# A change to a kernel

A Trainium2 kernel in Tile. Each change is traced through the code before it is run; then its result is given, and at the end why.

## The inputs

From the reference program:

~~~python
kernel_name = 'mk_gps_d2_gnn_r16_2b2e33'
~~~

The reference program's inputs, by name, type and shape:

~~~text
x: float32 [3125, 256]
src: int32 [100000]
dst: int32 [100000]
edge_attr_64: float32 [100000, 64]
L0_gnn_Wq: float32 [256, 256]
L0_gnn_Wk: float32 [256, 256]
L0_gnn_Wv: float32 [256, 256]
L0_gnn_W1: float32 [64, 256]
L0_gnn_b1: float32 [256]
L0_gnn_W2: float32 [256, 8]
L0_gnn_b2: float32 [8]
L0_gnn_Wo: float32 [256, 256]
L0_gnn_bo: float32 [256]
L0_mix_w_qkv: float32 [256, 768]
L0_mix_b_qkv: float32 [768]
L0_mix_kln_g: float32 [32]
L0_mix_kln_b: float32 [32]
L0_mix_vln_g: float32 [32]
L0_mix_vln_b: float32 [32]
L0_mix_w1: float32 [256, 256]
L0_mix_b1: float32 [256]
L0_mix_w2: float32 [256, 256]
L0_mix_b2: float32 [256]
L0_ffn_gate_w: float32 [256, 8]
L0_ffn_gate_b: float32 [8]
L0_ffn_w1: float32 [8, 256, 1024]
L0_ffn_b1: float32 [8, 1024]
L0_ffn_w2: float32 [8, 1024, 256]
L0_ffn_b2: float32 [8, 256]
L1_gnn_W1: float32 [256, 256]
L1_gnn_W2: float32 [256, 256]
L1_gnn_b: float32 [256]
L1_mix_Wqkv: float32 [768, 256]
L1_mix_ln1_g: float32 [256]
L1_mix_ln1_b: float32 [256]
L1_mix_W1: float32 [256, 256]
L1_mix_b1: float32 [256]
L1_mix_W2: float32 [256, 256]
L1_mix_b2: float32 [256]
L1_mix_ln2_g: float32 [256]
L1_mix_ln2_b: float32 [256]
L1_ffn_attention_mask: float32 [8, 1, 1, 256]
L1_ffn_wr: float32 [256, 1]
L1_ffn_br: float32 [1]
L1_ffn_w1: float32 [256, 1024]
L1_ffn_b1: float32 [1024]
L1_ffn_w2: float32 [1024, 256]
L1_ffn_b2: float32 [256]
~~~

## The kernel

This version passes the check below. Parts that the changes do not touch are left out, as marked.

~~~python
import math
from contextlib import ExitStack
import concourse.bass as bass
import concourse.tile as tile
from concourse import mybir
from concourse._compat import with_exitstack
F32 = mybir.dt.float32
BF16 = mybir.dt.bfloat16
I32 = mybir.dt.int32
AF = mybir.ActivationFunctionType
ALU = mybir.AluOpType
AX = mybir.AxisListType
PSUM = bass.MemoryType.PSUM
N, E, D, H, FE = 3125, 100000, 256, 8, 64
HD = D // H
P, T = 125, 25
ET = E // P
G = 8
HI, LO = 49, 64
# ... lines 20 to 26 left out
NE, FF = 8, 1024
CAP = math.ceil(1.25 * N / NE)
KSEL = N // 2 - 1
NG, NR, KB = 40, 4, 5
GT = NR * KB
RUN = KB * P
W, WG = 32, 128
# ... lines 34 to 37 left out
NCW = -(-N // (2 * CW)) * 2
CT = 3
CE = CT * 128
CB = 400
LOWEST = 1.0e-20
def indirect(idx):
    return bass.IndirectOffsetOnAxis(ap=idx, axis=0)
def rows_of(ap, parts):
    n = 1
    for s in ap.shape:
        n *= s
    return bass.AP(tensor=ap.tensor, offset=ap.offset, ap=[[0, parts], [1, n]])
@with_exitstack
def kernel_body(ctx: ExitStack, tc: tile.TileContext, a, out):
    nc = tc.nc
    def dram(name, shape, dt=F32):
        return nc.dram_tensor(name, shape, dt, kind="Internal").ap()
    kv_tab = dram("kv_tab", (N, 2 * D))
    rec_tab = dram("rec_tab", (NREC, ROW))
    blk_tab = rec_tab.rearrange("(b r) c -> b (r c)", r=G)
    node_tab = dram("node_tab", (3, HI * LO))
# ... lines 59 to 66 stand in the diff
    o_tab = dram("o_tab", (N + WG, D + 1))
    ec_tab = dram("ec_tab", (E + CE, 2))
    first_tab = dram("first_tab", (E // T,))
    win_tab = dram("win_tab", (128, 2 * CT * NCW * 2), BF16)
    const = ctx.enter_context(tc.tile_pool(name="const", bufs=1))
    keep = ctx.enter_context(tc.tile_pool(name="keep", bufs=1))
    turn = [0]
    def evac(o, i, scale=1.0):
        turn[0] ^= 1
        if turn[0]:
            nc.vector.tensor_scalar_mul(o, i, scale) if scale != 1.0 else nc.vector.tensor_copy(o, i)
        else:
            nc.scalar.activation(o, i, AF.Copy, scale=scale)
    def col(t, shape):
        return t[:, :, None].to_broadcast(shape)
    def row(t, shape):
        return t[:, None, :].to_broadcast(shape)
    jp = const.tile([128, 128], I32, name="jp")
    nc.gpsimd.iota(jp, pattern=[[1, 128]], base=0, channel_multiplier=-1)
    ident = const.tile([128, 128], F32, name="ident")
    nc.vector.tensor_scalar(ident, jp, 0.0, None, op0=ALU.is_equal)
    identb = const.tile([128, 128], BF16, name="identb")
    nc.vector.tensor_scalar(identb, jp, 0.0, None, op0=ALU.is_equal)
    upper = const.tile([128, 128], F32, name="upper")
    nc.vector.tensor_scalar(upper, jp, 0.0, None, op0=ALU.is_gt)
    lower = const.tile([128, 128], F32, name="lower")
    nc.vector.tensor_scalar(lower, jp, 0.0, None, op0=ALU.is_lt)
    iota = const.tile([128, LO], F32, name="iota")
    nc.gpsimd.iota(iota, pattern=[[1, LO]], base=0, channel_multiplier=0,
                   allow_small_or_imprecise_dtypes=True)
    iotaw = const.tile([128, WG], F32, name="iotaw")
    nc.gpsimd.iota(iotaw, pattern=[[1, WG]], base=0, channel_multiplier=0,
                   allow_small_or_imprecise_dtypes=True)
    iotap = const.tile([128, 1], F32, name="iotap")
    nc.gpsimd.iota(iotap, pattern=[[0, 1]], base=0, channel_multiplier=1,
                   allow_small_or_imprecise_dtypes=True)
    ones = const.tile([128, 1], F32, name="ones")
    nc.vector.memset(ones, 1.0)
# ... lines 105 to 108 left out
    for h in range(4):
        s = slice(h * HD, (h + 1) * HD)
        nc.vector.memset(headmask[s, s], 1.0)
    X = keep.tile([P, T, D], F32, name="X")
    xv = a["x"].rearrange("(p t) d -> p t d", t=T)
    for g in range(5):
        nc.sync.dma_start(X[:, 5 * g:5 * g + 5, :], xv[:, 5 * g:5 * g + 5, :])
# ... lines 116 to 120 left out
    trip = keep.tile([1, 1], I32, name="trip")
    flag = keep.tile([1, 1], I32, name="flag")
    def load(pool, src, shape, name):
        t = pool.tile(shape, F32, name=name)
        nc.sync.dma_start(t, src)
        return t
    def load_w(pool, src, name):
        c = src.shape[0] // 128
        t = pool.tile([128, c, src.shape[1]], F32, name=name)
        nc.sync.dma_start(t, src.rearrange("(c p) n -> p c n", p=128))
        return t
    def load_row(pool, src, name, parts=P):
        n = 1
        for s in src.shape:
            n *= s
        t = pool.tile([parts, n], F32, name=name)
        nc.sync.dma_start(t, rows_of(src, parts))
        return t
    def rstd(o, var, scale=1.0):
        nc.scalar.activation(o, var, AF.Sqrt, bias=eps5[:o.shape[0]], scale=scale)
        nc.vector.reciprocal(o, o)
    def one_hots(dst, values, codes):
        n, m = dst.shape[1:]
        nc.vector.tensor_tensor(dst.rearrange("p n (m o) -> p n m o", o=2),
                                values.rearrange("p (u m o) -> p u m o", u=1, o=2).to_broadcast([dst.shape[0], n, m // 2, 2]),
                                codes.rearrange("p n (u o) -> p n u o", u=1).to_broadcast([dst.shape[0], n, m // 2, 2]),
                                ALU.is_equal)
    def layernorm(pool, dst, src, name):
        mv = pool.tile([P, T, 2], F32, name=name + "_mv")
        rs = pool.tile([P, T], F32, name=name + "_rs")
        st = pool.tile([P, T, 6], F32, name=name + "_st")
        for g in range(5):
            r = range(5 * g, 5 * g + 5)
            for t in r:
                nc.vector.bn_stats(st[:, t, :], src[:, t, :])
                nc.vector.bn_aggr(mv[:, t, :], st[:, t, :])
            rstd(rs[:, 5 * g:5 * g + 5], mv[:, 5 * g:5 * g + 5, 1])
            for t in r:
                nc.vector.tensor_scalar(dst[:, t, :], src[:, t, :], mv[:, t, 0:1], rs[:, t:t + 1],
                                        op0=ALU.subtract, op1=ALU.mult)
    def ln_tile(pool, dst, src, gamma, beta):
        st = pool.tile([P, 6], F32, name="lt_st")
        mv = pool.tile([P, 2], F32, name="lt_mv")
        rs = pool.tile([P, 1], F32, name="lt_rs")
        nc.vector.bn_stats(st, src)
        nc.vector.bn_aggr(mv, st)
        rstd(rs, mv[:, 1:2])
        nc.vector.tensor_scalar(dst, src, mv[:, 0:1], rs, op0=ALU.subtract, op1=ALU.mult)
        nc.gpsimd.tensor_mul(dst, dst, gamma)
        nc.gpsimd.tensor_add(dst, dst, beta)
    def transpose_tokens(psum, dst, src):
        for t in range(0, T, 2):
            nt = min(2, T - t)
            ps = psum.tile([128, 2, 2, P], F32, name="tr", bufs=2)
            for k in range(2):
                for i in range(nt):
                    nc.tensor.transpose(ps[:, k, i, :], src[:, t + i, k * 128:(k + 1) * 128], ident[:P, :P])
            evac(dst[:, :, t:t + nt, :], ps[:, :, :nt, :])
    def transpose_one(psum, dst, src):
        ps = psum.tile([128, 2, P], F32, name="tr", bufs=2)
        for k in range(2):
            nc.tensor.transpose(ps[:, k, :], src[:, k * 128:(k + 1) * 128], ident[:P, :P])
        evac(dst, ps)
    def mm(o, pairs):
        for i, (l, r) in enumerate(pairs):
            nc.tensor.matmul(o, l, r, start=i == 0, stop=i == len(pairs) - 1)
    BLOCKS = [(t, min(4, T - t)) for t in range(0, T, 4)]
    srcs = keep.tile([P, NG * GT], I32, name="srcs")
# ... lines 189 to 197 left out
    with tc.tile_pool(name="c1", bufs=1) as c1, tc.tile_pool(name="pc", bufs=2, space=PSUM) as pc:
        RP, RA = NG * NR // 2, 2 * KB
        flat = "(p j) -> p j"
        sr = c1.tile([RP, 2 * RUN], I32, name="sr")
        nc.sync.dma_start(sr, a["src"].rearrange(flat, p=RP))
        dr = c1.tile([RP, 2 * RUN], I32, name="dr")
        nc.sync.dma_start(dr, a["dst"].rearrange(flat, p=RP))
        nxt = c1.tile([RP, 2 * RUN], I32, name="nxt")
        nc.vector.memset(nxt, N)
        after = a["dst"][1:]
# ... lines 208 to 212 left out
        nc.vector.tensor_reduce(bad[:RP], nxt, AX.X, ALU.max)
# ... lines 214 to 227 left out
                ps = pc.tile([P, KB, RP], F32, name="ps")
# ... lines 229 to 264 left out
    with tc.tile_pool(name="c2", bufs=1) as c2, tc.tile_pool(name="pd", bufs=2, space=PSUM) as pd:
# ... lines 266 to 287 left out
        nc.vector.scalar_tensor_tensor(m, r, float(CW), m, op0=ALU.mult, op1=ALU.add)
# ... lines 289 to 298 left out
        junk = c2.tile([128, E // T], BF16, name="fjunk")
        flat_tab = ec_tab.rearrange("e (c o) -> (e c) o", o=1)
        for k0 in range(0, NCW, 128):
# ... lines 302 to 310 left out
            nc.gpsimd.indirect_dma_start(out=we[:nk].rearrange("p e c -> p (e c)"), out_offset=None, in_=flat_tab,
                                         in_offset=indirect(at[:nk, 0:1]))
# ... lines 313 to 318 left out
        nc.gpsimd.iota(wi, pattern=[[1, NCW]], base=0, channel_multiplier=0, allow_small_or_imprecise_dtypes=True)
        nc.vector.tensor_scalar_mul(wi, wi, -256.0)
        nc.vector.tensor_add(ecs, ecs, row(wi, [128, CT, NCW]))
        lo, hi = (c2.tile([128, CT * NCW], F32, name=n) for n in ("in_lo", "in_hi"))
# ... lines 323 to 325 left out
        nc.vector.scalar_tensor_tensor(lo, lo, 1.0, hi, op0=ALU.mult, op1=ALU.mult, accum_out=inside)
        ps = pd.tile([128, CT, 128], F32, name="wps")
# ... lines 328 to 334 left out
    with tc.tile_pool(name="a1", bufs=1) as a1, tc.tile_pool(name="a2", bufs=2) as a2, \
            tc.tile_pool(name="pa", bufs=1, space=PSUM) as pa:
        xn = a1.tile([P, T, D], F32, name="xn")
# ... lines 338 to 347 left out
            ps = pa.tile([128, 512], F32, name="mm", bufs=2)
# ... lines 349 to 352 left out
            ps = pa.tile([128, 512], F32, name="mm", bufs=2)
# ... lines 354 to 363 left out
        for part, n in (("hi", HI), ("lo", LO)):
            iotas[part] = a1.tile([P, 2 * -(-n // 2)], BF16, name="iota_" + part)
            nc.gpsimd.iota(iotas[part], pattern=[[1, 2 * -(-n // 2)]], base=0, channel_multiplier=0,
                           allow_small_or_imprecise_dtypes=True)
        digits = {}
        digit = a1.tile([P, NG * GT], I32, name="digit")
        for part, op, by in (("hi", ALU.logical_shift_right, 6), ("lo", ALU.bitwise_and, LO - 1)):
            nc.vector.tensor_single_scalar(digit, srcs, by, op=op)
            digits[part] = a1.tile([P, NG * GT, 2], BF16, name="s" + part)
# ... lines 373 to 375 left out
        for j in range(0, NG * GT, G):
            ohs = []
            for part, n in (("hi", HI), ("lo", LO)):
                ohs.append(a2.tile([P, G, 2 * -(-n // 2)], BF16, name="oh_" + part))
# ... lines 380 to 398 left out
        for t in range(T):
            ps = pa.tile([128, 512], F32, name="mm", bufs=2)
# ... lines 401 to 407 left out
            sq = a2.tile([P, 16, HD], F32, name="sq")
# ... lines 409 to 424 left out
        w1 = load_w(a1, a["L0_mix_w1"], "w1")
        w2 = load_w(a1, a["L0_mix_w2"], "w2")
        b1 = load(a1, a["L0_mix_b1"], [128, 2], "b1")
        b2 = load_row(a1, a["L0_mix_b2"], "b2")
        for t0, nt in BLOCKS:
            n = nt * P
            xb = [xT[:, k, t0:t0 + nt, :] for k in range(2)]
            qb = a2.tile([128, 2, 4 * P], F32, name="qb")
            for c in range(2):
                ps = pa.tile([128, 512], F32, name="mm", bufs=2)
# ... lines 435 to 438 left out
                ps = pa.tile([128, 512], F32, name="mm", bufs=2)
                mm(ps[:, :n], [(kvm[:, c, :], qb[:, c, :n])])
                nc.vector.tensor_add(rb[:, c, :n], ps[:, :n], xb[c].rearrange("d t p -> d (t p)"))
            hb = a2.tile([128, 2, 4 * P], F32, name="hb")
            for c in range(2):
                ps = pa.tile([128, 512], F32, name="mm", bufs=2)
# ... lines 445 to 448 left out
                ps = pa.tile([128, 512], F32, name="mm", bufs=2)
# ... lines 450 to 473 left out
        ps = psum.tile([128, 512], F32, name="tr", bufs=2)
        then(nc.tensor.matmul(ps[:, :n], m, u, start=True, stop=True))
        return ps[:, :n]
    with tc.tile_pool(name="l1", bufs=1) as l1, tc.tile_pool(name="l2", bufs=2) as l2, \
            tc.tile_pool(name="pl", bufs=1, space=PSUM) as pl:
# ... lines 479 to 500 left out
        before = [None]
        def pe(x):
            if before[0] is not None:
                tc.add_manual_dep(x.ins, before[0], NOSYNC, reason="order of matmuls")
# ... lines 505 to 512 left out
                tps = pl.tile([128, 4, 128], F32, name="tr", bufs=2)
# ... lines 514 to 544 left out
                biases[g] = l2.tile([P, NR, KB, H], F32, name="bias")
            tps = pl.tile([128, 4, 128], F32, name="tr", bufs=2)
# ... lines 547 to 615 left out
            tps = pl.tile([128, 512], F32, name="tr", bufs=2)
# ... lines 617 to 621 left out
            tps = pl.tile([128, 512], F32, name="tr", bufs=2)
# ... lines 623 to 639 left out
                cps = pl.tile([128, 512], F32, name="tr", bufs=2)
# ... lines 641 to 660 left out
            low = l2.tile([WG, H], F32, name="low")
# ... lines 662 to 674 left out
        tps = pl.tile([128, 512], F32, name="tr", bufs=2)
# ... lines 676 to 688 left out
    with tc.If(nc.values_load(flag[0:1, 0:1], min_val=0, max_val=1)):
        with tc.tile_pool(name="qp", bufs=1) as qp:
            Q = qp.tile([P, T, D], F32, name="Q")
            with tc.tile_pool(name="q3p", bufs=1) as q3p:
# ... lines 693 to 697 left out
            with tc.tile_pool(name="ed", bufs=1) as ed:
# ... lines 699 to 708 left out
                digits = {}
# ... lines 710 to 719 left out
                def onehots(pool, which, j, n):
# ... lines 721 to 723 left out
                    lo = pool.tile([P, n, LO], BF16, name="oh_lo")
                    nc.vector.tensor_tensor(lo, col(digits[which + "lo"][:, j:j + n], [P, n, LO]),
                                            row(iota[:P, :], [P, n, LO]), ALU.is_equal)
                    return hi, lo
                first_base = ed.tile([HI, LO], F32, name="first_base")
                with tc.tile_pool(name="b1", bufs=1) as b1, tc.tile_pool(name="b2", bufs=2) as b2, \
                        tc.tile_pool(name="pb", bufs=1, space=PSUM) as pb:
                    counts = {w: pb.tile([HI, LO], F32, name="count_" + w) for w in "d"}
                    for j in range(0, ET, G):
                        for w in "d":
                            hi, lo = onehots(b2, w, j, G)
# ... lines 735 to 747 left out
                    ps = pb.tile([128, 2, 2, P], F32, name="tr", bufs=2)
# ... lines 749 to 754 left out
                    ps = pb.tile([128, 512], F32, name="mm", bufs=2)
# ... lines 756 to 761 left out
                    ps = pb.tile([128, 2, 2, P], F32, name="tr", bufs=2)
# ... lines 763 to 774 left out
                with tc.tile_pool(name="e1", bufs=1) as e1, tc.tile_pool(name="e2", bufs=2) as e2, \
                        tc.tile_pool(name="e3", bufs=3) as e3, tc.tile_pool(name="pe", bufs=1, space=PSUM) as pe:
# ... lines 777 to 783 left out
                    base = e3.tile([HI, G, LO], F32, name="base")
                    nc.vector.tensor_copy(base[:, 0, :], first_base)
                    junk = e1.tile([P, P], BF16, name="junk")
                    for j in range(0, ET, G):
                        ef = e3.tile([P, G, FE], F32, name="ef")
                        nc.sync.dma_start(ef, efv[:, j:j + G, :])
                        hi, lo = onehots(e2, "d", j, G)
# ... lines 791 to 796 left out
                            nxt = e3.tile([HI, G, LO], F32, name="base")
# ... lines 798 to 806 left out
                        if j + G < ET:
                            base = nxt
# ... lines 809 to 812 left out
                        rank = e2.tile([P, G], F32, name="rank")
                        for i0 in range(0, G, 4):
                            rps = pe.tile([128, 4, P], F32, name="tr", bufs=2)
# ... lines 816 to 818 left out
                            for i in range(4):
                                q = i0 + i
                                nc.vector.scalar_tensor_tensor(junk, rps[:P, i, :], dstv[:, j + q:j + q + 1],
                                                               lower[:P, :P], op0=ALU.is_equal, op1=ALU.mult,
                                                               accum_out=rank[:, q:q + 1])
                        place = e2.tile([P, G], I32, name="place")
                        nc.vector.tensor_add(place, at, rank)
                        tps = pe.tile([128, 4, P], F32, name="tr", bufs=2)
# ... lines 827 to 849 left out
            with tc.tile_pool(name="y1", bufs=1) as l1, tc.tile_pool(name="y2", bufs=2) as l2, \
                    tc.tile_pool(name="y3", bufs=3) as l3, tc.tile_pool(name="py", bufs=2, space=PSUM) as pl:
# ... lines 852 to 864 left out
                with tc.For_i(0, n, 1):
                    bi = block_indices(l2, step)
                    nc.vector.tensor_scalar_add(step, step, 1.0)
                    for t in range(T):
                        rec = l3.tile([P, G, ROW], F32, name="rec")
                        nc.gpsimd.indirect_dma_start(out=rec.rearrange("p g c -> p (g c)"), out_offset=None, in_=blk_tab,
                                                     in_offset=indirect(bi[:, t:t + 1]))
# ... lines 872 to 874 left out
                        for s in range(G):
                            nc.gpsimd.indirect_dma_start(out=kv[:, s, :], out_offset=None, in_=kv_tab,
                                                         in_offset=indirect(si[:, s:s + 1]), bounds_check=N - 1,
                                                         oob_is_err=False)
# ... lines 879 to 902 left out
                        ps = pl.tile([P, D], F32, name="ps")
# ... lines 904 to 911 left out
                for t in range(T):
                    o = l2.tile([P, D + 1], F32, name="o")
                    nc.vector.tensor_tensor(o[:, :D].rearrange("p (h d) -> p h d", d=HD),
                                            acc[:, t, :].rearrange("p (h d) -> p h d", d=HD),
                                            col(den[:, t, :], [P, H, HD]), ALU.mult)
                    nc.vector.tensor_copy(o[:, D:], hasin[:, t:t + 1])
                    nc.sync.dma_start(orows[:, t, :], o)
    with tc.tile_pool(name="u1", bufs=1) as u1, tc.tile_pool(name="u2", bufs=2) as u2, \
            tc.tile_pool(name="pu", bufs=2, space=PSUM) as pu:
        wo = load_w(u1, a["L0_gnn_Wo"], "wo")
        bo = load_row(u1, a["L0_gnn_bo"], "bo")
        orows = o_tab[:N].rearrange("(p t) c -> p t c", t=T)
        for g in range(5):
# ... lines 925 to 927 left out
            for i in range(5):
# ... lines 929 to 931 left out
                ps = pu.tile([P, D], F32, name="ps")
# ... lines 933 to 935 left out
                nc.gpsimd.tensor_add(X[:, t, :], X[:, t, :], o)
    with tc.tile_pool(name="f1", bufs=1) as f1, tc.tile_pool(name="f2", bufs=2) as f2, \
            tc.tile_pool(name="pf", bufs=2, space=PSUM) as pf:
        zero = f1.tile([128, 1956], F32, name="zero")
# ... lines 940 to 943 left out
        gw = load_w(f1, a["L0_ffn_gate_w"], "gw")
        gbias = load_row(f1, a["L0_ffn_gate_b"], "gbias")
        b1 = load(f1, a["L0_ffn_b1"], [128, NE, 8], "fb1")
        b2 = f1.tile([128, NE, D], F32, name="fb2")
        nc.sync.dma_start(b2.rearrange("p e d -> p (e d)"), rows_of(a["L0_ffn_b2"], 128))
        wts = {}
        def load_expert(e):
            w1 = f2.tile([128, 2, FF], F32, name="w1")
            nc.sync.dma_start(w1, a["L0_ffn_w1"][e].rearrange("(c p) n -> p c n", p=128))
            w2 = f2.tile([128, 8, D], F32, name="w2")
            nc.sync.dma_start(w2, a["L0_ffn_w2"][e].rearrange("(c p) n -> p c n", p=128))
            wts[e] = w1, w2
        load_expert(0)
        load_expert(1)
        xn = f1.tile([P, T, D], F32, name="xn")
        layernorm(f1, xn, X, "ln1")
        lg = f1.tile([P, T, NE], F32, name="lg")
        for t in range(T):
            xt = f2.tile([128, 2, P], F32, name="xt")
            transpose_one(pf, xt, xn[:, t, :])
            ps = pf.tile([128, 512], F32, name="mm", bufs=2)
# ... lines 965 to 967 left out
        r1 = f1.tile([P, T], F32, name="r1")
        nc.vector.tensor_reduce(r1, lg, AX.X, ALU.max)
        nc.vector.tensor_sub(lg, lg, col(r1, S3))
        nc.scalar.activation(lg, lg, AF.Exp)
        nc.vector.tensor_reduce(r1, lg, AX.X, ALU.add)
        nc.vector.reciprocal(r1, r1)
        nc.vector.tensor_mul(lg, lg, col(r1, S3))
        prob = f1.tile([P, T], F32, name="prob")
        nc.vector.tensor_reduce(prob, lg, AX.X, ALU.max)
        one = f1.tile(S3, F32, name="one")
        nc.vector.tensor_tensor(one, lg, col(prob, S3), ALU.is_equal)
        nc.vector.tensor_scalar(one, one, -float(NE), float(NE), op0=ALU.mult, op1=ALU.add)
        nc.vector.tensor_add(one, one, row(iota[:P, :NE], S3))
        expert = f1.tile([P, T], F32, name="expert")
        nc.vector.tensor_reduce(expert, one, AX.X, ALU.min)
        nc.vector.tensor_tensor(one, row(iota[:P, :NE], S3), col(expert, S3), ALU.is_equal)
        cum = f1.tile(S3, F32, name="cum")
        nc.vector.tensor_copy(cum[:, 0, :], one[:, 0, :])
        for t in range(1, T):
            nc.vector.tensor_add(cum[:, t, :], cum[:, t - 1, :], one[:, t, :])
        ps = pf.tile([128, 512], F32, name="mm", bufs=2)
        mm(ps[:P, :NE], [(upper[:P, :P], cum[:, T - 1, :])])
        before = f1.tile([P, NE], F32, name="before")
        nc.vector.tensor_copy(before, ps[:P, :NE])
        nc.vector.tensor_add(cum, cum, row(before, S3))
        nc.vector.tensor_mul(cum, cum, one)
        pos = f1.tile([P, T], F32, name="pos")
        nc.vector.tensor_reduce(pos, cum, AX.X, ALU.add)
        nc.vector.tensor_scalar_add(pos, pos, -1.0)
        kept = f1.tile([P, T], F32, name="kept")
        nc.vector.tensor_scalar(kept, pos, float(CAP), None, op0=ALU.is_lt)
        weight = f1.tile([P, T], F32, name="weight")
        nc.vector.tensor_mul(weight, prob, kept)
        slot = f1.tile([P, T], F32, name="slot")
        nc.vector.tensor_scalar_mul(slot, expert, float(CAP))
        gi = f1.tile([P, T], I32, name="gi")
        nc.vector.scalar_tensor_tensor(gi, pos, float(CAP - 1), slot, op0=ALU.min, op1=ALU.add)
        nc.vector.tensor_add(slot, slot, pos)
        nc.vector.tensor_scalar(kept, kept, -SKIP, SKIP, op0=ALU.mult, op1=ALU.add)
        pi = f1.tile([P, T], I32, name="pi")
        nc.vector.tensor_add(pi, slot, kept)
        for t in range(T):
            s = nc.gpsimd.indirect_dma_start(out=moe_in, out_offset=indirect(pi[:, t:t + 1]), in_=xn[:, t, :],
                                             in_offset=None, bounds_check=NE * CAP - 1, oob_is_err=False)
            tc.declare_no_dep(s.ins, group="slots", reason="each token has its own slot")
            tc.add_to_no_dep_group("slots", s.ins)
        SUB = [(0, 123), (123, 123), (246, 123), (369, 120)]
        for e in range(NE):
            w1, w2 = wts.pop(e)
            bt = f2.tile([128, 2, CAP], F32, name="bt")
            pss = [pf.tile([128, 512], F32, name="tr", bufs=2) for _ in range(2)]
            for s0, ns in SUB:
                xe = f2.tile([128, D], F32, name="xe", bufs=4)
                nc.sync.dma_start(xe[:ns], moe_in[e * CAP + s0:e * CAP + s0 + ns, :])
                for k in range(2):
                    nc.tensor.transpose(pss[k][:, s0:s0 + ns], xe[:ns, k * 128:(k + 1) * 128], ident[:ns, :ns])
            for k in range(2):
                evac(bt[:, k, :], pss[k][:, :CAP])
            hT = f2.tile([128, 8, CAP], F32, name="hT")
            for f in range(8):
                ps = pf.tile([128, 512], F32, name="mm", bufs=2)
                mm(ps[:, :CAP], [(w1[:, k, f * 128:(f + 1) * 128], bt[:, k, :]) for k in range(2)])
                nc.scalar.activation(hT[:, f, :], ps[:, :CAP], AF.Relu, bias=b1[:, e, f:f + 1])
            for s0, ns in SUB:
                ps = pf.tile([128, 512], F32, name="mm", bufs=2)
                mm(ps[:ns, :D], [(hT[:, f, s0:s0 + ns], w2[:, f, :]) for f in range(8)])
                y = f2.tile([128, D], F32, name="y", bufs=4)
                nc.vector.tensor_add(y[:ns], ps[:ns, :D], b2[:ns, e, :])
                nc.scalar.dma_start(moe_out[e * CAP + s0:e * CAP + s0 + ns, :], y[:ns])
            if e + 2 < NE:
                load_expert(e + 2)
        big = f1.tile([P, 5, D], F32, name="big")
        nc.gpsimd.memset(big, 10000.0)
        nbig = f1.tile([P, 5, D], F32, name="nbig")
        nc.gpsimd.memset(nbig, -10000.0)
        for g in range(5):
            y = f2.tile([P, 5, D], F32, name="yg")
            for i in range(5):
                t = 5 * g + i
                nc.gpsimd.indirect_dma_start(out=y[:, i, :], out_offset=None, in_=moe_out,
                                             in_offset=indirect(gi[:, t:t + 1]))
                nc.vector.tensor_scalar(y[:, i, :], y[:, i, :], weight[:, t:t + 1], None, op0=ALU.mult)
            r = f2.tile([P, 5, D], F32, name="yr")
            nc.gpsimd.memset(r, 0.0)
            ok = f2.tile([P, 5, D], I32, name="ok")
            nc.vector.tensor_tensor(ok, y, y, ALU.is_equal)
            nc.vector.copy_predicated(r, ok, y)
            nc.vector.tensor_scalar(ok, y, FLT_MAX, None, op0=ALU.is_gt)
            nc.vector.copy_predicated(r, ok, big)
            nc.vector.tensor_scalar(ok, y, -FLT_MAX, None, op0=ALU.is_lt)
            nc.vector.copy_predicated(r, ok, nbig)
            s = X[:, 5 * g:5 * g + 5, :]
            nc.vector.tensor_add(s, s, r)
    with tc.tile_pool(name="g1", bufs=1) as g1:
        xn = g1.tile([P, T, D], F32, name="xn")
        layernorm(g1, xn, X, "ln2")
        rod = g1.tile([P, T], F32, name="rod")
# ... lines 1065 to 1071 stand in the diff
            win_rows = win_tab.rearrange("p (c j o) -> p c j o", c=2, o=2)
            values = m1.tile([128, T * CW], BF16, name="values")
            nc.gpsimd.iota(values, pattern=[[1, T * CW]], base=0, channel_multiplier=0,
                           allow_small_or_imprecise_dtypes=True)
            feat_rows = feat_tab[:N].rearrange("(p t) d -> p t d", t=T)
            for g in range(5):
                f = m2.tile([P, 5, D], F32, name="feat")
                for i in range(5):
                    t = 5 * g + i
                    nc.vector.tensor_scalar(f[:, i, :], xn[:, t, :], rod[:, t:t + 1], None, op0=ALU.mult)
                nc.sync.dma_start(feat_rows[:, 5 * g:5 * g + 5, :], f)
                for i in range(3):
                    p = f3[:, 5 * g:5 * g + 5, i, :]
                    nc.scalar.activation(p, f, AF.Copy)
                    if i < 2:
                        f, whole = m2.tile([P, 5, D], F32, name=f"rest{i}", bufs=1), f
                        nc.vector.tensor_sub(f, whole, p)
            zrow = m1.tile([1, D], F32, name="zrow")
            nc.vector.memset(zrow, 0.0)
            nc.sync.dma_start(feat_tab[N:N + 1, :], zrow)
            def adjacency(b):
                adj = m2.tile([P, T, CB], BF16, name="adj")
# ... lines 1094 to 1096 left out
                for k in range(k0, k1, 2):
                    op = m2.tile([128, 2 * CT, P + 1], BF16, name="op", bufs=3)
                    oc = m2.tile([128, 2 * CT, T * CW], BF16, name="oc", bufs=3)
                    for c, oh in enumerate((op, oc)):
                        one_hots(oh, values[:, :oh.shape[2]], ends_of[:, c, (k - k0) * CT:(k - k0 + 2) * CT, :])
# ... lines 1102 to 1109 left out
            for b in range(-(-N // CB)):
                adj = adjacency(b)
                n = min(CB, N - b * CB)
                sps = [pm.tile([128, 512], F32, name=f"sum{c}") for c in range(2)]
# ... lines 1114 to 1119 left out
                for c in range(2):
                    evac(ST[:, c, :, p0:p0 + np_].rearrange("f t p -> f p t"),
                         sps[c][:, :n].rearrange("f (p t) -> f p t", t=T))
        with tc.If(nc.values_load(flag[0:1, 0:1], min_val=0, max_val=1)):
            with tc.tile_pool(name="sp", bufs=1) as sp, tc.tile_pool(name="z1", bufs=1) as z1, \
                    tc.tile_pool(name="z2", bufs=2) as z2, tc.tile_pool(name="z3", bufs=3) as z3, \
                    tc.tile_pool(name="pz", bufs=2, space=PSUM) as pz:
# ... lines 1127 to 1131 left out
                with tc.For_i(0, n, 1):
                    bi = block_indices(z2, step)
                    nc.vector.tensor_scalar_add(step, step, 1.0)
                    for t in range(T):
                        rec = z3.tile([P, G, ROW], F32, name="rec")
                        nc.gpsimd.indirect_dma_start(out=rec.rearrange("p g c -> p (g c)"), out_offset=None, in_=blk_tab,
                                                     in_offset=indirect(bi[:, t:t + 1]))
                        si = z3.tile([P, G], I32, name="si")
                        nc.vector.tensor_scalar_min(si, rec[:, :, H], float(N))
                        ft = z3.tile([P, G, D], F32, name="ft")
                        for s in range(G):
                            nc.gpsimd.indirect_dma_start(out=ft[:, s, :], out_offset=None, in_=feat_tab,
                                                         in_offset=indirect(si[:, s:s + 1]))
                        ps = pz.tile([P, D], F32, name="ps")
                        mm(ps, [(ident[:P, :P], ft[:, s, :]) for s in range(G)])
                        nc.vector.tensor_add(S[:, t, :], S[:, t, :], ps)
                for t in range(T):
                    transpose_one(pz, ST[:, :, t, :], S[:, t, :])
        with tc.tile_pool(name="h1", bufs=1) as h1, tc.tile_pool(name="h2", bufs=2) as h2, \
                tc.tile_pool(name="ph", bufs=1, space=PSUM) as ph:
            xT = h1.tile([128, 2, T, P], F32, name="xT")
            transpose_tokens(ph, xT, xn)
            wk = load_w(h1, a["L1_mix_Wqkv"], "wm")
            w1 = load_w(h1, a["L1_mix_W1"], "mw1")
            w2 = load_w(h1, a["L1_mix_W2"], "mw2")
            b1 = load(h1, a["L1_mix_b1"], [128, 2], "mb1")
            b2 = load_row(h1, a["L1_mix_b2"], "mb2")
            lng = [load_row(h1, a[f"L1_mix_ln{i}_g"], f"ln{i}g") for i in (1, 2)]
            lnb = [load_row(h1, a[f"L1_mix_ln{i}_b"], f"ln{i}b") for i in (1, 2)]
# ... lines 1161 to 1188 stand in the diff
            kvacc = [ph.tile([128, 129], F32, name=f"kvacc{c}") for c in range(2)]
            vts = [h1.tile([P, 2, 129], F32, name=f"vt{i}") for i in range(2)]
            for v in vts:
                nc.vector.memset(v[:, :, 128:], 1.0)
# ... lines 1193 to 1200 stand in the diff
                    nc.tensor.matmul(kvacc[c], kt[:, c * 128:(c + 1) * 128], vt[:, c, :], start=t == 0, stop=t == T - 1)
            kvm = h1.tile([128, 2, 132], F32, name="kvm")
# ... lines 1203 to 1215 stand in the diff
                    t = t0 + i
                    ps = ph.tile([128, 2, 132], F32, name="mm", bufs=4)
                    for c in range(2):
                        nc.tensor.matmul(ps[:P, c, :], qb[:, c, i * P:(i + 1) * P], kvm[:, c, :], start=True, stop=True)
                    z = h2.tile([P, 2, 4], F32, name="z")
                    nc.vector.tensor_scalar_add(z, ps[:P, :, 128:], 1.0e-6)
                    nc.vector.reciprocal(z, z)
                    tt = h2.tile([P, D], F32, name="tt")
                    nc.vector.tensor_tensor(tt.rearrange("p (c h d) -> p c h d", c=2, d=HD),
                                            ps[:P, :, :128].rearrange("p c (h d) -> p c h d", d=HD),
                                            z[:, :, :, None].to_broadcast([P, 2, 4, HD]), ALU.mult)
# ... lines 1227 to 1233 stand in the diff
                    nc.scalar.activation(hb[:, c, :n], ps[:, :n], AF.Gelu, bias=b1[:, c:c + 1])
                for i in range(nt):
                    t = t0 + i
                    ps = ph.tile([128, 512], F32, name="mm", bufs=4)
                    mm(ps[:P, :D], [(hb[:, k, i * P:(i + 1) * P], w2[:, k, :]) for k in range(2)])
                    y = h2.tile([P, D], F32, name="y")
                    nc.vector.tensor_add(y, ps[:P, :D], b2)
                    nc.vector.tensor_add(y, y, x1[:, i, :])
# ... lines 1242 to 1320 stand in the diff
    import numpy as np
    r = {k: np.asarray(v) for k, v in inputs.items() if k not in _UNUSED}
    by_part = lambda w: w.reshape(*w.shape[:-1], H, 3, HD).swapaxes(-3, -2).reshape(*w.shape)
    columns = lambda b: b.reshape(-1, 128).T
    r["L0_mix_w_qkv"] = by_part(r["L0_mix_w_qkv"])
    b = by_part(r.pop("L0_mix_b_qkv"))
    r["L0_mix_b_q"], r["L0_mix_b_kv"] = columns(b[:D]), b[D:]
    for k in ("L0_gnn_b1", "L0_mix_b1", "L1_mix_b1", "L1_ffn_b1"):
        r[k] = columns(r[k])
    r["L0_ffn_b1"] = r["L0_ffn_b1"].reshape(NE, FF // 128, 128).transpose(2, 0, 1)
    for k in ("L1_mix_Wqkv", "L1_mix_W1", "L1_mix_W2"):
        r[k] = r[k].T
    return {k: np.ascontiguousarray(v) for k, v in r.items()}
def kernel(**inputs):
    import numpy as _np
    import concourse.bacc as _bacc
    import concourse.tile as _tile
    from concourse import mybir as _mybir
    from concourse.bass_utils import run_bass_kernel_spmd as _run
    nc = _bacc.Bacc("TRN2", target_bir_lowering=False, num_devices=1)
    arrays, args = {}, {}
    for name, v in _laid_out(inputs).items():
        arrays[f"in_{name}_dram"] = v
        args[name] = nc.dram_tensor(f"in_{name}_dram", v.shape, _mybir.dt.from_np(v.dtype), kind="ExternalInput").ap()
    outs = []
    for i, (shape, dtype) in enumerate(_OUTS):
        dt = _mybir.dt.from_np(_np.dtype(dtype))
        outs.append(nc.dram_tensor(f"out_{i}_dram", shape, dt, kind="ExternalOutput").ap())
# ... lines 1349 to 1352 left out
~~~

## The check

Each version is built for the chip and then run in the instruction-level simulator with its race detector on. The run must end, and the outputs must be finite and agree with the reference within bounds. A version can fail by a data race, a semaphore race, a deadlock, NaN or inf, wrong values, a read of memory that it has not written, or a refusal by the build. The simulator fills memory that was never written with NaN and refuses most reads of bytes that still belong to an earlier tile. Tile gives a tile its slot at its first write; tiles of one tag take their slots in the order in which the code first writes them, while other ready work may be reordered; a deadlock over slots is found when the kernel is built.

## Change 1, to the kernel above

~~~diff
--- before.py
+++ after.py
@@ -59,8 +59,6 @@
     moe_in = dram("moe_in", (NE * CAP, D))
     moe_out = dram("moe_out", (NE * CAP, D))
     feat_tab = dram("feat_tab", (N + 1, D))
-    sel_in = dram("sel_in", (KSEL, D))
-    sel_out = dram("sel_out", (KSEL, D))
     w_tab = dram("w_tab", (N,))
     q_tab = dram("q_tab", (N + WG, 3 * D), BF16)
     dl_tab = dram("dl_tab", (E,), BF16)
@@ -1065,7 +1063,8 @@
         nc.vector.tensor_scalar_max(rod, outdeg, 1.0)
         nc.scalar.activation(rod, rod, AF.Sqrt)
         nc.vector.reciprocal(rod, rod)
-        ST = g1.tile([128, 2, T, P], F32, name="ST")
+        STY = g1.tile([128, T * D], F32, name="STY")
+        ST = STY[:, :2 * T * P].rearrange("f (c t p) -> f c t p", c=2, p=P)
         with tc.tile_pool(name="m1", bufs=1) as m1, tc.tile_pool(name="m2", bufs=2) as m2, \
                 tc.tile_pool(name="pm", bufs=2, space=PSUM) as pm:
             f3 = m1.tile([P, T, 3, D], BF16, name="f3")
@@ -1161,28 +1160,34 @@
             gw1 = load_w(h1, a["L1_gnn_W1"], "gw1")
             gw2 = load_w(h1, a["L1_gnn_W2"], "gw2")
             gb = load_row(h1, a["L1_gnn_b"], "gb")
+            f1 = load_w(h1, a["L1_ffn_w1"], "fw1")
+            f2 = load_w(h1, a["L1_ffn_w2"], "fw2")
+            fb1 = load(h1, a["L1_ffn_b1"], [128, 8], "fb1")
+            fb2 = load_row(h1, a["L1_ffn_b2"], "fb2")
+            wr = load_row(h1, a["L1_ffn_wr"], "wr")
+            br = load_row(g1, a["L1_ffn_br"], "br")
             for t in range(T):
-                pT = h2.tile([128, 2, P], F32, name="pT")
+                pT = h2.tile([128, D], F32, name="pT")[:, :2 * P].rearrange("f (c p) -> f c p", c=2)
                 nc.gpsimd.tensor_mul(pT, ST[:, :, t, :], xT[:, :, t, :])
                 ps = ph.tile([128, 512], F32, name="mm", bufs=4)
                 mm(ps[:P, :D], [(ST[:, k, t, :], gw1[:, k, :]) for k in range(2)]
                    + [(pT[:, k, :], gw2[:, k, :]) for k in range(2)])
-                em = h2.tile([P, D], F32, name="em")
+                em = h2.tile([P, D], F32, name="tt")
                 nc.vector.tensor_scalar(em, ps[:P, :D], rod[:, t:t + 1], None, op0=ALU.mult)
                 ps = ph.tile([128, 512], F32, name="mm", bufs=4)
                 mm(ps[:P, :D], [(xT[:, k, t, :], gw1[:, k, :]) for k in range(2)])
                 nc.vector.tensor_add(em, em, ps[:P, :D])
                 nc.vector.scalar_tensor_tensor(em, em, hasin[:, t:t + 1], gb, op0=ALU.mult, op1=ALU.add)
                 nc.vector.scalar_tensor_tensor(em, em, 0.01, em, op0=ALU.mult, op1=ALU.max)
-                sq = h2.tile([P, D], F32, name="sq")
+                sq = h2.tile([P, D], F32, name="y")
                 nrm = h2.tile([P, 1], F32, name="nrm")
                 nc.vector.scalar_tensor_tensor(sq, em, 1.0, em, op0=ALU.mult, op1=ALU.mult, accum_out=nrm)
                 nc.scalar.activation(nrm, nrm, AF.Sqrt)
                 nc.vector.tensor_scalar_max(nrm, nrm, 1.0e-12)
                 nc.vector.reciprocal(nrm, nrm)
                 nc.vector.scalar_tensor_tensor(X[:, t, :], em, nrm, X[:, t, :], op0=ALU.mult, op1=ALU.add)
-            def elu1(dst, ps, pool, name):
-                lo = pool.tile(list(dst.shape), F32, name=name)
+            def elu1(dst, ps, pool, name, bufs=2):
+                lo = pool.tile(list(dst.shape), F32, name=name, bufs=bufs)
                 nc.vector.tensor_scalar_min(lo, ps, 0.0)
                 nc.scalar.activation(lo, lo, AF.Exp)
                 nc.vector.scalar_tensor_tensor(dst, ps, 0.0, lo, op0=ALU.max, op1=ALU.add)
@@ -1193,8 +1198,8 @@
             for t in range(T):
                 ps = ph.tile([128, 512], F32, name="mm", bufs=4)
                 mm(ps[:P], [(xT[:, k, t, :], wk[:, k, D:]) for k in range(2)])
-                kt = h2.tile([P, D], F32, name="kt")
-                elu1(kt, ps[:P, :D], h2, "klo")
+                kt = h2.tile([P, D], F32, name="tt")
+                elu1(kt, ps[:P, :D], h2, "y")
                 vt = vts[t % 2]
                 nc.scalar.activation(vt[:, :, :128], ps[:P, D:].rearrange("p (c e) -> p c e", c=2), AF.Copy)
                 for c in range(2):
@@ -1203,13 +1208,13 @@
             for c in range(2):
                 nc.vector.tensor_mul(kvm[:, c, :128], kvacc[c][:, :128], headmask)
                 nc.vector.tensor_scalar(kvm[:, c, 128:], headmask[:, ::HD], kvacc[c][:, 128:], None, op0=ALU.mult)
-            for t0, nt in BLOCKS:
+            def mixer(t0, nt):
                 n = nt * P
-                qb = h2.tile([128, 2, 4 * P], F32, name="qb")
+                qb = h2.tile([128, 2, 4 * P], F32, name="qb", bufs=3)
                 for c in range(2):
                     ps = ph.tile([128, 512], F32, name="mm", bufs=4)
                     mm(ps[:, :n], [(wk[:, k, c * 128:(c + 1) * 128], xT[:, k, t0:t0 + nt, :]) for k in range(2)])
-                    elu1(qb[:, c, :n], ps[:, :n], h2, "qlo")
+                    elu1(qb[:, c, :n], ps[:, :n], h2, "qlo", 1)
                 x1 = h2.tile([P, 4, D], F32, name="x1")
                 x1T = h2.tile([128, 2, 4 * P], F32, name="x1T")
                 for i in range(nt):
@@ -1227,7 +1232,7 @@
                     nc.vector.tensor_add(tt, tt, xn[:, t, :])
                     ln_tile(h2, x1[:, i, :], tt, lng[0], lnb[0])
                     transpose_one(ph, x1T[:, :, i * P:(i + 1) * P], x1[:, i, :])
-                hb = h2.tile([128, 2, 4 * P], F32, name="hb")
+                hb = h2.tile([128, 2, 4 * P], F32, name="qb", bufs=3)
                 for c in range(2):
                     ps = ph.tile([128, 512], F32, name="mm", bufs=4)
                     mm(ps[:, :n], [(w1[:, k, c * 128:(c + 1) * 128], x1T[:, k, :n]) for k in range(2)])
@@ -1242,79 +1247,108 @@
                     o = h2.tile([P, D], F32, name="o")
                     ln_tile(h2, o, y, lng[1], lnb[1])
                     nc.gpsimd.tensor_add(X[:, t, :], X[:, t, :], o)
-    with tc.tile_pool(name="s1", bufs=1) as s1, tc.tile_pool(name="s2", bufs=2) as s2, \
-            tc.tile_pool(name="pk", bufs=2, space=PSUM) as pk:
-        w1 = load_w(s1, a["L1_ffn_w1"], "w1")
-        w2 = load_w(s1, a["L1_ffn_w2"], "w2")
-        b1 = load(s1, a["L1_ffn_b1"], [128, 8], "b1")
-        b2 = load_row(s1, a["L1_ffn_b2"], "b2", 128)
-        wr = load_row(s1, a["L1_ffn_wr"], "wr")
-        br = load_row(s1, a["L1_ffn_br"], "br")
-        xn = s1.tile([P, T, D], F32, name="xn")
-        layernorm(s1, xn, X, "ln3")
-        w = s1.tile([P, T], F32, name="w")
-        for t in range(T):
-            junk = s2.tile([P, D], F32, name="junk")
-            nc.vector.scalar_tensor_tensor(junk, xn[:, t, :], 1.0, wr, op0=ALU.mult, op1=ALU.mult,
-                                           accum_out=w[:, t:t + 1])
-            nc.gpsimd.tensor_add(X[:, t, :], X[:, t, :], xn[:, t, :])
-        nc.vector.tensor_scalar(w, w, br, None, op0=ALU.add)
-        nc.sync.dma_start(w_tab.rearrange("(p t) -> p t", t=T), w)
-        wall = s1.tile([P, P, T], F32, name="wall")
-        nc.sync.dma_start(wall.rearrange("p q t -> p (q t)"), rows_of(w_tab, P))
-        rank = s1.tile([P, T], F32, name="rank")
-        ties = s1.tile([P, T], F32, name="ties")
-        scr = s1.tile([P, P, T], BF16, name="scr")
-        for t in range(T):
-            nc.vector.tensor_scalar(scr, wall, w[:, t:t + 1], 0.0, op0=ALU.is_gt, op1=ALU.add,
-                                    accum_out=rank[:, t:t + 1])
-            nc.vector.scalar_tensor_tensor(scr, wall, w[:, t:t + 1], col(lower[:P, :P], [P, P, T]),
-                                           op0=ALU.is_equal, op1=ALU.mult, accum_out=ties[:, t:t + 1])
-        nc.vector.tensor_add(rank, rank, ties)
-        for t in range(1, T):
-            nc.vector.tensor_scalar(scr[:, 0, :t], w[:, :t], w[:, t:t + 1], 0.0, op0=ALU.is_equal, op1=ALU.add,
-                                    accum_out=ties[:, t:t + 1])
-        nc.vector.tensor_add(rank[:, 1:], rank[:, 1:], ties[:, 1:])
-        ri = s1.tile([P, T], I32, name="ri")
-        nc.vector.tensor_copy(ri, rank)
-        for t in range(T):
-            s = nc.gpsimd.indirect_dma_start(out=sel_in, out_offset=indirect(ri[:, t:t + 1]), in_=xn[:, t, :],
-                                             in_offset=None, bounds_check=KSEL - 1, oob_is_err=False)
-            tc.declare_no_dep(s.ins, group="ranks", reason="each token has its own rank")
-            tc.add_to_no_dep_group("ranks", s.ins)
-        SB, NS = 98, 4
-        for s0 in range(0, KSEL, SB * NS):
-            n = min(SB * NS, KSEL - s0)
-            subs = [(i, min(SB, n - i)) for i in range(0, n, SB)]
-            bt = s2.tile([128, 2, SB * NS], F32, name="bt")
-            pss = [pk.tile([128, 512], F32, name="tr", bufs=2) for _ in range(2)]
-            for i, ns in subs:
-                xe = s2.tile([128, D], F32, name="xe", bufs=4)
-                nc.sync.dma_start(xe[:ns], sel_in[s0 + i:s0 + i + ns, :])
-                for k in range(2):
-                    nc.tensor.transpose(pss[k][:, i:i + ns], xe[:ns, k * 128:(k + 1) * 128], ident[:ns, :ns])
-            for k in range(2):
-                evac(bt[:, k, :n], pss[k][:, :n])
-            hT = s2.tile([128, 8, SB * NS], F32, name="hT")
-            for f in range(8):
-                ps = pk.tile([128, 512], F32, name="mm", bufs=3)
-                mm(ps[:, :n], [(w1[:, k, f * 128:(f + 1) * 128], bt[:, k, :n]) for k in range(2)])
-                nc.scalar.activation(hT[:, f, :n], ps[:, :n], AF.Gelu_apprx_tanh, bias=b1[:, f:f + 1])
-            for i, ns in subs:
-                ps = pk.tile([128, 512], F32, name="mm", bufs=3)
-                mm(ps[:ns, :D], [(hT[:, f, i:i + ns], w2[:, f, :]) for f in range(8)])
-                y = s2.tile([128, D], F32, name="y", bufs=4)
-                nc.vector.tensor_add(y[:ns], ps[:ns, :D], b2[:ns])
-                nc.scalar.dma_start(sel_out[s0 + i:s0 + i + ns, :], y[:ns])
-        ov = out.rearrange("(p t) d -> p t d", t=T)
-        for g in range(5):
-            for t in range(5 * g, 5 * g + 5):
-                y = s2.tile([P, D], F32, name="yt", bufs=4)
-                nc.vector.memset(y, 0.0)
-                nc.gpsimd.indirect_dma_start(out=y, out_offset=None, in_=sel_out, in_offset=indirect(ri[:, t:t + 1]),
-                                             bounds_check=KSEL - 1, oob_is_err=False)
-                nc.vector.scalar_tensor_tensor(X[:, t, :], y, w[:, t:t + 1], X[:, t, :], op0=ALU.mult, op1=ALU.add)
-            nc.sync.dma_start(ov[:, 5 * g:5 * g + 5, :], X[:, 5 * g:5 * g + 5, :])
+            w = g1.tile([P, T], F32, name="w")
+            Y = STY[:P].rearrange("p (t d) -> p t d", d=D)
+            def ffn(t0, nt):
+                n, ts = nt * P, range(t0, t0 + nt)
+                st = h2.tile([P, 2, 6], F32, name="st3")
+                mv = h2.tile([P, 2, 2], F32, name="mv3")
+                rs = h2.tile([P, 2], F32, name="rs3")
+                for i, t in enumerate(ts):
+                    nc.vector.bn_stats(st[:, i, :], X[:, t, :])
+                    nc.vector.bn_aggr(mv[:, i, :], st[:, i, :])
+                rstd(rs[:, :nt], mv[:, :nt, 1])
+                bt = h2.tile([128, 2, 2 * P], F32, name="bt")
+                for i, t in enumerate(ts):
+                    x3 = h2.tile([128, D], F32, name="pT")[:P]
+                    nc.vector.tensor_scalar(x3, X[:, t, :], mv[:, i, 0:1], rs[:, i:i + 1], op0=ALU.subtract, op1=ALU.mult)
+                    transpose_one(ph, bt[:, :, i * P:(i + 1) * P], x3)
+                    junk = h2.tile([P, D], BF16, name="junk", bufs=1)
+                    nc.vector.scalar_tensor_tensor(junk, x3, 1.0, wr, op0=ALU.mult, op1=ALU.mult,
+                                                   accum_out=w[:, t:t + 1])
+                    nc.gpsimd.tensor_add(X[:, t, :], X[:, t, :], x3)
+                hT = []
+                for f in range(8):
+                    ps = ph.tile([128, 512], F32, name="mm", bufs=4)
+                    mm(ps[:, :n], [(f1[:, k, f * 128:(f + 1) * 128], bt[:, k, :n]) for k in range(2)])
+                    hT.append(h2.tile([128, 2 * P], F32, name="hT", bufs=11))
+                    nc.scalar.activation(hT[f][:, :n], ps[:, :n], AF.Gelu_apprx_tanh, bias=fb1[:, f:f + 1])
+                for i, t in enumerate(ts):
+                    ps = ph.tile([128, 512], F32, name="mm", bufs=4)
+                    mm(ps[:P, :D], [(hT[f][:, i * P:(i + 1) * P], f2[:, f, :]) for f in range(8)])
+                    nc.vector.tensor_add(Y[:, t, :], ps[:P, :D], fb2)
+            for i, (t0, nt) in enumerate(BLOCKS):
+                mixer(t0, nt)
+                if i:
+                    for t in range(t0 - 4, t0, 2):
+                        ffn(t, 2)
+            ffn(t0, nt)
+        with tc.tile_pool(name="s1", bufs=1) as s1, tc.tile_pool(name="pk", bufs=2, space=PSUM) as pk:
+            nc.vector.tensor_scalar(w, w, br, None, op0=ALU.add)
+            nc.sync.dma_start(w_tab.rearrange("(p t) -> p t", t=T), w)
+            wall = s1.tile([128, N], F32, name="wall")
+            nc.sync.dma_start(wall, rows_of(w_tab, 128))
+            scr = s1.tile([128, N], BF16, name="scr")
+            digits = [(25, 128), (18, 128), (11, 128), (4, 128), (0, 16)]
+            part = s1.tile([128, 1], I32, name="part")
+            nc.gpsimd.iota(part, pattern=[[0, 1]], base=0, channel_multiplier=1)
+            cands = s1.tile([128, len(digits)], I32, name="cands")
+            for i, (shift, n) in enumerate(digits):
+                nc.vector.tensor_scalar(cands[:, i:i + 1], part, n - 1, shift, op0=ALU.bitwise_and,
+                                        op1=ALU.logical_shift_left)
+            best = s1.tile([128, 1], I32, name="best")
+            nc.vector.memset(best, -2 ** 31)
+            thr = s1.tile([128, 1], I32, name="thr")
+            turn = s1.tile([128, 1], I32, name="turn")
+            def as_float(v):
+                nc.vector.tensor_scalar(turn, v, 31, 1, op0=ALU.arith_shift_right, op1=ALU.logical_shift_right)
+                nc.vector.tensor_tensor(thr, v, turn, ALU.bitwise_xor)
+            cand = s1.tile([128, 1], I32, name="cand")
+            low = s1.tile([128, 1], I32, name="low")
+            cnt = s1.tile([128, 1], F32, name="cnt")
+            for i, (shift, n) in enumerate(digits):
+                nc.vector.tensor_tensor(cand, best, cands[:, i:i + 1], ALU.bitwise_xor)
+                nc.vector.tensor_single_scalar(low, cand, 23, op=ALU.logical_shift_right)
+                nc.vector.tensor_scalar(low, low, 256.0, None, op0=ALU.is_equal)
+                nc.vector.tensor_single_scalar(low, low, 23, op=ALU.logical_shift_left)
+                nc.vector.tensor_tensor(cand, cand, low, ALU.bitwise_or)
+                as_float(cand)
+                nc.vector.tensor_scalar(scr, wall, thr.bitcast(F32), 0.0, op0=ALU.is_ge, op1=ALU.add, accum_out=cnt)
+                nc.vector.tensor_scalar(cnt, cnt, float(KSEL), None, op0=ALU.is_ge)
+                ps = pk.tile([128, 1], F32, name="sum")
+                nc.tensor.matmul(ps, ones.to_broadcast([128, 128]), cnt, start=True, stop=True)
+                nc.vector.tensor_scalar(low, ps, n / 128.0, -1.0, op0=ALU.mult, op1=ALU.add)
+                nc.vector.tensor_single_scalar(low, low, shift, op=ALU.logical_shift_left)
+                nc.vector.tensor_tensor(best, best, low, ALU.bitwise_xor)
+            as_float(best)
+            tf = thr.bitcast(F32)[:P]
+            more, same = (s1.tile([P, T], F32, name=n) for n in ("more", "same"))
+            mores, sames = (s1.tile([P, 1], F32, name=n) for n in ("mores", "sames"))
+            nc.vector.tensor_scalar(more, w, tf, 0.0, op0=ALU.is_gt, op1=ALU.add, accum_out=mores)
+            nc.vector.tensor_scalar(same, w, tf, 0.0, op0=ALU.is_equal, op1=ALU.add, accum_out=sames)
+            ps = pk.tile([128, 1], F32, name="sum")
+            mm(ps[:P], [(ones[:P].to_broadcast([P, P]), mores), (upper[:P, :P], sames)])
+            cum = [s1.tile([P, T], F32, name=f"cum{i}") for i in range(2)]
+            nc.vector.tensor_copy(cum[0], same)
+            d = 1
+            while d < T:
+                nc.vector.tensor_copy(cum[1][:, :d], cum[0][:, :d])
+                nc.vector.tensor_add(cum[1][:, d:], cum[0][:, d:], cum[0][:, :T - d])
+                cum.reverse()
+                d *= 2
+            nc.vector.tensor_scalar(cum[0], cum[0], ps[:P], float(KSEL), op0=ALU.add, op1=ALU.is_le)
+            nc.vector.tensor_mul(same, same, cum[0])
+            nc.vector.tensor_max(more, more, same)
+            chosen = s1.tile([P, T], I32, name="chosen")
+            nc.vector.tensor_copy(chosen, more)
+            ov = out.rearrange("(p t) d -> p t d", t=T)
+            for g in range(5):
+                r = slice(5 * g, 5 * g + 5)
+                for t in range(5 * g, 5 * g + 5):
+                    nc.vector.scalar_tensor_tensor(Y[:, t, :], Y[:, t, :], w[:, t:t + 1], X[:, t, :], op0=ALU.mult,
+                                                   op1=ALU.add)
+                nc.vector.copy_predicated(X[:, r, :], chosen[:, r, None].to_broadcast([P, 5, D]), Y[:, r, :])
+                nc.sync.dma_start(ov[:, r, :], X[:, r, :])
 _OUTS = [((N, D), "float32")]
 _UNUSED = ("L1_ffn_attention_mask",)
 def _laid_out(inputs):
~~~

### Trace

1. Hunks in order.
- Hunk 1 drops DRAM `sel_in` and `sel_out`.
- Hunk 2 makes `ST` a view of the first 6250 columns of `STY`, [128, 6400] fp32 in `g1`.
- Hunk 3 loads the FFN weights into `h1` and `br` into `g1`, widens `pT` to [128, 256], renames `em` to tag "tt" and `sq` to "y", and gives `elu1` a `bufs` argument.
- Hunk 4 renames `kt` to "tt" and its scratch to "y".
- Hunk 5 wraps the block loop in `mixer`, gives "qb" 3 slots and "qlo" 1.
- Hunk 6 moves `hb` to tag "qb".
- Hunk 7 removes pools `s1`, `s2`, `pk` and the rank scatter. It adds `w`, `Y` (a view of `STY`), `ffn` for every token, a bitwise threshold search with PSUM tag "sum", and a predicated output.

2. Does SBUF fit while `h1` and `h2` are open? Bytes per partition, rounded up to 32:
- `const`: five fp32/int32 [128,128] tiles including `headmask` (shape assumed) 2560, `identb` 256, `iota` 256, `iotaw` 512, two columns 64: 3648.
- `keep`: `X` 25600, `srcs` 3200, `trip` and `flag` 64: 28864.
- `g1`: `xn` 25600, ln2 statistics 960, `rod` 128, `STY` 25600, `br` 32, `w` 128: 52448.
- `h1`: `xT` 25024, `wk` 6144, four [128,2,256] weights 8192, seven rows (`mb2`, four ln rows, `gb`, `fb2`) and `wr` 8192, `f1` and `f2` 16384, `vts` 2112, `kvm` 1056, biases 64: 67168.
- `h2`: "pT", "tt", "y", "o" 8192; "qb" 3×4000 = 12000; "qlo" 2016; `x1` 8192; `x1T` 8000; `bt` 4032; `junk` 512; "hT" 11×1024 = 11264; small tiles about 600: 54808.
The sum is 206936. The Trainium skill, SBUF — State Buffer, gives about 208 KiB usable, 212992 bytes, leaving about 6 KB. Lines 105 to 108, 116 to 120 and 189 to 197 are left out, so further `const` and `keep` tiles are not counted. The printed total fits.

3. PSUM in `ph`: "tr" 2 banks, "mm" 4, `kvacc0` and `kvacc1` 1 each, 8 in all. `ffn` uses only "tr" and "mm". `pk` opens after `ph` closes and takes 2.

4. Do the shared tags deadlock? "tt" and "y" hold one live tile per trip in each loop, with 2 slots. In `mixer`, `qb` and `hb` are two tiles in 3 slots. "qlo" is finished by the `scalar_tensor_tensor` in `elu1` before c=1 needs it. "hT" needs 8 tiles live until the second `mm` of a call and has 11. The next call's fourth `hT` waits for hT[0], whose readers come earlier in the code. `x3` is released after the transpose, the `accum_out` product and the GpSimd add. Every release depends on earlier-written instructions only, so no cycle forms.

5. Is every token covered? `BLOCKS` is (0,4), (4,4) … (20,4), (24,1). At i=1, `ffn(0,2)` and `ffn(2,2)` run; at i=3, t=8 and 10; at i=6, t=20 and 22. The trailing `ffn(t0, nt)` is `ffn(24,1)`, where n=125 and every access is cut to `:nt` or `:n`. All 25 columns of `w` and `Y` are written, each after `mixer` added `o` to that `X[:, t, :]`.

6. Does `Y` overwrite `ST` early? `Y[:, t, :]` covers columns 256t to 256t+255 on 125 partitions. All reads of `ST` stand in the first `for t in range(T)` loop, before any `ffn`, and both views belong to the one tile `STY`, whose access history Tile tracks. Columns 6250 to 6399 are never part of `ST`; `nc.vector.tensor_add(Y[:, t, :], ps[:P, :D], fb2)` writes them at t=24 before the output loop reads them. Likewise the `pT` view reads only the 250 columns it wrote. `x3` is read from `X` before `tensor_add(X, X, x3)` changes it, a tracked write-after-read.

7. Rebound names. `turn` becomes a tile in the same scope that `evac` closes over, but no `evac` or `transpose_one` is traced after that line. `f1` and `f2` shadow closed pools. `part`, `digits` and `low` are rebound before use. None is read stale.

8. The search logic. `best` starts at 0x80000000, so `best` xor an unsigned key gives a signed key. `as_float` forms `turn` = (v>>31 arithmetic)>>1 logical, which is 0x7fffffff for negative v and 0 otherwise; the xor maps the key monotonically to float bits. Round 0 has candidates p<<25. p=0 gives 0xffffffff, a NaN; p=1 gives 0xfdffffff, about −4e37; p=64 gives key 0, which the `low` lines leave alone because 0>>23 is not 256; p=127 gives 0x7e000000. The fix `low == 256` fires for keys 0x80000000 to 0x807fffff only, here p=0: bit 23 is set, and the xor gives 0xff7fffff, which is −FLT_MAX. The NaN named above is therefore removed before `thr` is read. Later rounds stay near the finite KSEL-th value.
The count of passing partitions is c ≥ 1, since digit 0 repeats the previous best; `low` = c·n/128 − 1. In the last round `part & 15` repeats each digit 8 times, and 8k·16/128 − 1 = k − 1. Shifts 25, 18, 11, 4, 0 cover 32 bits. `thr` ends as the 1561st largest `w`.

9. Integer legality. The Trainium skill, DVE: scalar operands, raw-bit mode, states that AND, OR, XOR and logical shifts are exact on the 32-bit lane and that the fp32 path is exact below 2^24. The values converted through fp32 are at most 511. Each two-op instruction pairs bitwise with bitwise or arithmetic with arithmetic. −2^31 is exact in fp32 as well. `thr.bitcast(F32)` is a [128,1] pointer scalar. Whether the builder accepts `arith_shift_right` paired with a logical shift, the Trainium skill does not say.

10. Matmul and PSUM operands. `ones.to_broadcast([128, 128])` is a stationary operand with step 0 in the free dimension; partitions come from dim 0, and each output partition gets the sum of `cnt`. The Trainium skill does not say that a zero step is refused or accepted there. `mm(ps[:P], …)` gives the total of `mores` plus `sames` of lower partitions, since `upper[k, m]` is 1 for m > k, in one group opened by `start`. `ps[:P]` is then a pointer scalar, which the Trainium skill, PSUM — Partial Sum Buffer, does not count as a tensor input. No GpSimd instruction touches PSUM.

11. Ties and output. The doubling scan runs d = 1, 2, 4, 8, 16 between two buffers, writing all 25 columns each time; after `cum.reverse()` the result is `cum[0]`. A tied token is kept when mores + earlier ties + itself ≤ 1561, in order p·25+t, which equals the old rank < KSEL. Chosen tokens get `Y·w + X`, the others keep `X`, as the zeroed `y` gave before. `w_tab` is written, then read as 3125 floats per partition, a DRAM read-after-write that Tile tracks. The removed `declare_no_dep` group covered only the removed scatters.

12. Weighing. No fault follows from the printed lines. The open risks are refusals: about 6 KB of SBUF margin against uncounted tiles, then the broadcast stationary operand and the shift pair. The riskiest new access is the read of `Y` over `ST`'s bytes, closed by `nc.vector.tensor_add(Y[:, t, :], ps[:P, :D], fb2)` for all 25 t after the last `ST` read. The forecast is a pass.

Verdict before the run: it passes the check (chance of passing: 62 in 100).

### Result

The version passed the check. It also gave the right result on a Trainium2 chip.

## Why change 1 passed

A near version produced NaN or inf:

~~~text
NonfiniteError: thr_44184 has 1 nan elements, 0.78125%
~~~

From that version to this one:

~~~diff
--- before.py
+++ after.py
@@ -1306,13 +1306,14 @@
             cand = s1.tile([128, 1], I32, name="cand")
             low = s1.tile([128, 1], I32, name="low")
-            lowf = s1.tile([128, 1], F32, name="lowf")
             cnt = s1.tile([128, 1], F32, name="cnt")
             for i, (shift, n) in enumerate(digits):
                 nc.vector.tensor_tensor(cand, best, cands[:, i:i + 1], ALU.bitwise_xor)
+                nc.vector.tensor_single_scalar(low, cand, 23, op=ALU.logical_shift_right)
+                nc.vector.tensor_scalar(low, low, 256.0, None, op0=ALU.is_equal)
+                nc.vector.tensor_single_scalar(low, low, 23, op=ALU.logical_shift_left)
+                nc.vector.tensor_tensor(cand, cand, low, ALU.bitwise_or)
                 as_float(cand)
-                nc.vector.tensor_single_scalar(low, cand, 23, op=ALU.logical_shift_right)
-                nc.vector.tensor_scalar(lowf, low, 256.0, None, op0=ALU.is_equal)
                 nc.vector.tensor_scalar(scr, wall, thr.bitcast(F32), 0.0, op0=ALU.is_ge, op1=ALU.add, accum_out=cnt)
-                nc.vector.scalar_tensor_tensor(cnt, cnt, float(KSEL), lowf, op0=ALU.is_ge, op1=ALU.max)
+                nc.vector.tensor_scalar(cnt, cnt, float(KSEL), None, op0=ALU.is_ge)
                 ps = pk.tile([128, 1], F32, name="sum")
                 nc.tensor.matmul(ps, ones.to_broadcast([128, 128]), cnt, start=True, stop=True)
~~~

The weakest place was round 0 of the threshold search. `best` is `-2 ** 31` and partition 0's candidate digit is 0, so `cand` there is 0x80000000. `as_float` xors it with 0x7fffffff and writes 0xffffffff into `thr`, a NaN when read through `thr.bitcast(F32)`. The other 127 partitions are finite, from 0xfdffffff at partition 1 to 0x7e000000 at partition 127.

The near version called `as_float(cand)` on the raw key and repaired only the count afterwards, with `op1=ALU.max` against `lowf`. Its message, "thr_44184 has 1 nan elements, 0.78125%", is 1 of 128 elements, which matches that one partition. The rule comes from the check and the message: a NaN that an instruction like this one reads as float fails the run even where later code would mask it.

This version mends the key first. `cand` shifted right by 23 equals 256 on partition 0, `low` becomes bit 23, and `nc.vector.tensor_tensor(cand, cand, low, ALU.bitwise_or)` gives 0x80800000 before `as_float(cand)`. `thr` is then 0xff7fffff, −FLT_MAX. Every finite `w` passes `is_ge` against it, so digit 0 still counts.

The near version on a chip: not run. Its `max` with `lowf` would likely have given the same count. This version was right on a chip.

The trace in hindsight. Step 8 decided it: it derived the NaN 0xffffffff on partition 0 and closed it with the `low` lines, giving 0xff7fffff.

Step 2 rested on left-out lines: it assumed the shape of `headmask` and left further tiles uncounted. Its sum, 206936 of about 208 KiB, recounts correctly. Step 8's "Later rounds stay near the finite KSEL-th value" rested on unprinted input values.

The build, simulator and chip runs settle the open doubts for this kernel: SBUF fits, the shift pair in `as_float` and the zero-step stationary `ones.to_broadcast` are accepted, and `Y` over `ST` raised no race. Step 12 named `Y` as riskiest; the near version's failure points to `thr`.

To carry over. Where a change builds float thresholds from integer bit patterns and reads them through a bitcast, compute the extreme candidates by hand. Check that NaN patterns are removed before the tile is read as float, not masked afterwards.
